# A change to a kernel

A Trainium2 kernel in Tile. Each change is traced through the code before it is run; then its result is given, and at the end why.

## The inputs

The reference program's inputs, by name, type and shape:

~~~text
L0_attn_x: float32 [4, 512, 256]
L0_attn_wq: float32 [2048, 256]
L0_attn_wk: float32 [512, 256]
L0_attn_wv: float32 [512, 256]
L0_attn_wo: float32 [256, 2048]
L0_attn_key_weights: float32 [16]
L0_ffn_router_w: float32 [256, 8]
L0_ffn_router_b: float32 [8]
L0_ffn_expert_w: float32 [8, 256, 256]
L0_ffn_expert_b: float32 [8, 256]
L0_ffn_proj_w: float32 [256, 256]
L0_ffn_proj_b: float32 [256]
L0_ffn_norm_w: float32 [256]
~~~

## The kernel

This version passes the check below.

~~~python
import math
from contextlib import ExitStack
import concourse.bass as bass
import concourse.tile as tile
from concourse import mybir
from concourse.masks import make_causal_mask, make_identity, make_upper_triangular
from concourse._compat import with_exitstack
F32 = mybir.dt.float32
I32 = mybir.dt.int32
AF = mybir.ActivationFunctionType
ALU = mybir.AluOpType
AX = mybir.AxisListType
P = 128
B = 4
S = 512
D = 256
H = 16
KV = 4
G = H // KV
HD = 128
E = 8
NC = D // P
NT = S // P
HALF = HD // 2
BL = 32
NB = P // BL
GB = 2
NK = GB * NT
SLOTS = 2 * NK + E - 1
PAIRS = (SLOTS + 1) // 2
EH = E // 2
LN_EPS = 1e-5
RMS_EPS = 1e-6
LOWEST = -3.0e38
@with_exitstack
def macaron_kernel(ctx: ExitStack, tc: tile.TileContext, x, wq, wk, wv, wo, key_weights, router_w, router_b,
                   expert_w, expert_b, proj_w, proj_b, norm_w, cos, sin, ramp, out):
    nc = tc.nc
    const = ctx.enter_context(tc.tile_pool(name="const", bufs=1))
    work = ctx.enter_context(tc.tile_pool(name="work", bufs=2))
    small = ctx.enter_context(tc.tile_pool(name="small", bufs=3))
    psum = ctx.enter_context(tc.tile_pool(name="psum", bufs=2, space=bass.MemoryType.PSUM))
    dram = ctx.enter_context(tc.tile_pool(name="dram", bufs=1, space=bass.MemoryType.DRAM))
    xs = [const.tile([P, NT, D], F32, tag=f"x{b}", name=f"x{b}") for b in range(B)]
    rw = const.tile([P, NC, E], F32, tag="rw", name="rw")
    rb = const.tile([P, E], F32, tag="rb", name="rb")
    rmp = const.tile([P, E], F32, tag="rmp", name="rmp")
    pw = const.tile([P, NC, D], F32, tag="pw", name="pw")
    pb = const.tile([P, D], F32, tag="pb", name="pb")
    nw = const.tile([P, D], F32, tag="nw", name="nw")
    wq_sb = const.tile([P, NC, H * HD], F32, tag="wq", name="wq_sb")
    wk_sb = const.tile([P, NC, KV * HD], F32, tag="wk", name="wk_sb")
    wv_sb = const.tile([P, NC, KV * HD], F32, tag="wv", name="wv_sb")
    wo_sb = const.tile([P, H, D], F32, tag="wo", name="wo_sb")
    kws = const.tile([P, H], F32, tag="kws", name="kws")
    cos_sb = const.tile([P, S], F32, tag="cos", name="cos_sb")
    sin_sb = const.tile([P, S], F32, tag="sin", name="sin_sb")
    def load_x(b):
        nc.sync.dma_start(xs[b], x[b * S : (b + 1) * S, :].rearrange("(t p) d -> p t d", p=P))
    load_x(0)
    nc.scalar.dma_start(rw, router_w.rearrange("(c p) e -> p c e", p=P))
    nc.scalar.dma_start(rb, router_b.partition_broadcast(P))
    nc.scalar.dma_start(rmp, ramp.partition_broadcast(P))
    def experts(who, bias_queue):
        ews = [work.tile([P, EH, NC, D], F32, tag="turned", name=f"ew_{who}_{i}") for i in range(2)]
        eb = work.tile([P, E, D], F32, tag="prT", name=f"eb_{who}")
        for j in range(4):
            for c in range(NC):
                e = 2 * j
                nc.sync.dma_start(
                    ews[e // EH][:, e % EH : e % EH + 2, c, :],
                    expert_w[e : e + 2, c * P : (c + 1) * P, :].rearrange("e p f -> p e f"),
                )
        bias_queue.dma_start(
            eb.rearrange("p e f -> p (e f)"), expert_b.rearrange("e f -> (e f)").partition_broadcast(P)
        )
        return ews, eb
    dense = {0: experts(0, nc.scalar)}
    nc.scalar.dma_start(pw, proj_w.rearrange("(c p) f -> p c f", p=P))
    nc.scalar.dma_start(pb, proj_b.partition_broadcast(P))
    nc.scalar.dma_start(nw, norm_w.partition_broadcast(P))
    for b in range(1, B):
        load_x(b)
    nc.sync.dma_start(wk_sb, wk.rearrange("(c p) n -> p c n", p=P))
    nc.sync.dma_start(wv_sb, wv.rearrange("(c p) n -> p c n", p=P))
    nc.sync.dma_start(cos_sb, cos)
    nc.sync.dma_start(sin_sb, sin)
    nc.sync.dma_start(kws, key_weights.partition_broadcast(P))
    nc.sync.dma_start(wq_sb, wq.rearrange("(c p) n -> p c n", p=P))
    nc.sync.dma_start(wo_sb, wo)
    wb = dram.tile([E, P, NC + 1, D], F32, tag="wb", name="wb")
    for i in range(2):
        nc.sync.dma_start(
            wb[i * EH : (i + 1) * EH, :, :NC, :].rearrange("e p c f -> p e (c f)"),
            dense[0][0][i].rearrange("p e c f -> p e (c f)"),
        )
    nc.sync.dma_start(wb[:, :, NC, :].rearrange("e p f -> p e f"), dense[0][1])
    ident = const.tile([P, P], F32, tag="ident", name="ident")
    make_identity(nc, ident)
    mask = const.tile([P, S], F32, tag="mask", name="mask")
    nc.gpsimd.memset(mask[:, : S - P], 0.0)
    make_causal_mask(nc, mask[:, S - P :], mask_val=LOWEST)
    mhalf = const.tile([P, NT], F32, tag="mhalf", name="mhalf")
    nc.gpsimd.memset(mhalf, -0.5)
    before = const.tile([P, P], F32, tag="before", name="before")
    make_upper_triangular(nc, before, val=1.0, diag=False)
    ones = const.tile([P, P], F32, tag="ones", name="ones")
    nc.gpsimd.memset(ones, 1.0)
    tri = const.tile([P, E, E], F32, tag="tri", name="tri")
    nc.gpsimd.memset(tri, 1.0)
    nc.gpsimd.affine_select(
        out=tri, in_=tri, compare_op=ALU.is_gt, fill=0.0, base=0, pattern=[[1, E], [-1, E]], channel_multiplier=0
    )
    count = const.tile([P, P], F32, tag="count", name="count")
    nc.gpsimd.iota(count, pattern=[[1, P]], base=0, channel_multiplier=0, allow_small_or_imprecise_dtypes=True)
    tens = const.tile([P, NK], F32, tag="tens", name="tens")
    nc.gpsimd.iota(tens, pattern=[[P, NK]], base=0, channel_multiplier=0, allow_small_or_imprecise_dtypes=True)
    token = const.tile([P, NK], F32, tag="token", name="token")
    nc.gpsimd.iota(token, pattern=[[P, NK]], base=0, channel_multiplier=1, allow_small_or_imprecise_dtypes=True)
    nc.gpsimd.tensor_scalar_mul(nw, nw, 0.5)
    nc.gpsimd.tensor_scalar_mul(kws, kws, 1.0 / math.sqrt(HD))
    def layernorm(b, xn, who):
        mv = small.tile([P, NT, 2], F32, tag="mv", name=f"mv_{who}")
        rstd = small.tile([P, NT], F32, tag="rstd", name=f"rstd_{who}")
        for t in range(NT):
            st = small.tile([P, nc.vector.BN_STATS_DIM], F32, tag="st", name=f"st_{who}_{t}")
            nc.vector.bn_stats(st, xs[b][:, t, :])
            nc.vector.bn_aggr(mv[:, t, :], st)
        nc.gpsimd.tensor_scalar_add(rstd, mv[:, :, 1], LN_EPS)
        nc.gpsimd.tensor_tensor(rstd, rstd, mhalf, ALU.pow)
        yield
        for t in range(NT):
            nc.vector.tensor_scalar(
                xn[:, t, :], xs[b][:, t, :], mv[:, t, 0:1], rstd[:, t : t + 1], ALU.subtract, ALU.mult
            )
        yield
    def transposed(xn, xnT, who):
        for c in range(NC):
            pt = psum.tile([P, S], F32, tag="pt", name=f"ptx_{who}_{c}")
            for t in range(NT):
                nc.tensor.transpose(pt[:, t * P : (t + 1) * P], xn[:, t, c * P : (c + 1) * P], ident)
            nc.scalar.copy(xnT[:, c, :], pt)
    def ffn_route(f, b, group=None):
        who = f"f{f}_{b}"
        k = NT * (b - group.first) if group else 0
        if group:
            xn = work.tile([P, NT, D], F32, tag="xf", name=f"xn_{who}", bufs=1)
            xnT = work.tile([P, NC, S], F32, tag="xfT", name=f"xnT_{who}", bufs=1)
        else:
            both = work.tile([P, 2, NT * D], F32, tag="v", name=f"xn_{who}")
            xn = both[:, 0, :].rearrange("p (t d) -> p t d", d=D)
            xnT = both[:, 1, :].rearrange("p (c s) -> p c s", s=S)
        yield from layernorm(b, xn, who)
        transposed(xn, xnT, who)
        if group:
            rows = slice(k * P, (k + NT) * P)
            nc.gpsimd.dma_start(group.xn[rows, :].rearrange("(t p) d -> p t d", p=P), xn)
        yield
        pl = psum.tile([P, NT, E], F32, tag="pj", name=f"pl_{who}")
        for t in range(NT):
            for c in range(NC):
                nc.tensor.matmul(
                    pl[:, t, :], xnT[:, c, t * P : (t + 1) * P], rw[:, c, :], start=(c == 0), stop=(c == NC - 1)
                )
        yield
        def st8(n):
            return small.tile([P, NT, E], F32, tag=n, name=f"{n}_{who}", bufs=1)
        def st1(n):
            return small.tile([P, NT], F32, tag=n, name=f"{n}_{who}", bufs=1)
        def wide(a):
            return a.unsqueeze(2).to_broadcast([P, NT, E])
        ramp_b = rmp.unsqueeze(1).to_broadcast([P, NT, E])
        def pick(values, n):
            top, last = st1(f"top{n}"), st1(f"last{n}")
            hit = group.hits[:, n - 1, k : k + NT, :] if group else st8(f"hit{n}")
            nc.vector.tensor_reduce(top, values, AX.X, ALU.max)
            nc.vector.tensor_tensor(hit, values, wide(top), ALU.is_equal)
            nc.vector.tensor_tensor(hit, hit, ramp_b, ALU.mult)
            nc.vector.tensor_reduce(last, hit, AX.X, ALU.max)
            nc.vector.tensor_tensor(hit, hit, wide(last), ALU.is_equal)
            return top, hit
        lg, rest = st8("lg"), st8("rest")
        nc.vector.tensor_tensor(lg, pl, rb.unsqueeze(1).to_broadcast([P, NT, E]), ALU.add)
        top1, hit1 = pick(lg, 1)
        nc.vector.scalar_tensor_tensor(rest, hit1, LOWEST, lg, ALU.mult, ALU.add)
        top2, hit2 = pick(rest, 2)
        e2, w1 = st1("e2"), st1("w1")
        nc.vector.tensor_tensor(e2, top2, top1, ALU.subtract)
        nc.scalar.activation(e2, e2, AF.Exp)
        for t in range(NT):
            nc.gpsimd.tensor_tensor(xn[:, t, :], xn[:, t, :], pb, ALU.add)
        yield
        nc.vector.tensor_scalar_add(w1, e2, 1.0)
        nc.vector.reciprocal(w1, w1)
        if group:
            nc.vector.tensor_scalar_mul(group.w[:, 0, k : k + NT], w1, 0.5)
            nc.vector.tensor_tensor(group.w[:, 1, k : k + NT], e2, group.w[:, 0, k : k + NT], ALU.mult)
            nc.vector.tensor_tensor(group.both[:, k : k + NT, :], hit1, hit2, ALU.add)
            for i in range(k, k + NT):
                nc.gpsimd.tensor_tensor(group.above[:, i + 1, :], group.above[:, i, :], group.both[:, i, :], ALU.add)
            nc.gpsimd.dma_start(group.res[rows, :].rearrange("(t p) d -> p t d", p=P), xn)
            return
        fw = st8("fw")
        nc.vector.tensor_tensor(e2, e2, w1, ALU.mult)
        nc.vector.tensor_tensor(hit1, hit1, wide(w1), ALU.mult)
        nc.vector.tensor_tensor(hit2, hit2, wide(e2), ALU.mult)
        nc.vector.tensor_tensor(fw, hit1, hit2, ALU.add)
        dense_routed[f, b] = xn, xnT, fw
    def ffn_experts(f, b, t, routed, weights):
        _, xnT, fw = routed
        ews, eb = weights
        who = f"f{f}_{b}_{t}"
        acc = work.tile([P, 2, D], F32, tag="ga", name=f"acc_{who}")[:, 0, :]
        for j in range(E // 2):
            ph = psum.tile([P, 2, D], F32, tag="sc", name=f"ph_{who}_{j}", bufs=3)
            i = 2 * j % EH
            for c in range(NC):
                nc.tensor.matmul(
                    ph, xnT[:, c, t * P : (t + 1) * P], ews[2 * j // EH][:, i : i + 2, c, :],
                    start=(c == 0), stop=(c == NC - 1),
                )
            h = work.tile([P, 2, D], F32, tag="h", name=f"h_{who}_{j}")
            nc.vector.tensor_tensor(h, ph, eb[:, 2 * j : 2 * j + 2, :], ALU.add)
            s = work.tile([P, 2, D], F32, tag="tb", name=f"s_{who}_{j}", bufs=3)
            nc.scalar.activation(s, h, AF.Silu)
            for i in range(2):
                e = 2 * j + i
                if e == 0:
                    nc.vector.tensor_scalar_mul(acc, s[:, i, :], fw[:, t, 0:1])
                else:
                    nc.vector.scalar_tensor_tensor(acc, s[:, i, :], fw[:, t, e : e + 1], acc, ALU.mult, ALU.add)
        return acc
    class Group:
        def __init__(self, f, first):
            self.f, self.first = f, first
            self.xn = dram.tile([NK * P, D], F32, tag=f"xn{f}", name=f"xn_dram{f}")
            self.res = dram.tile([NK * P, D], F32, tag=f"res{f}", name=f"res{f}")
            self.rows = dram.tile([SLOTS * P, D], F32, tag=f"rows{f}", name=f"rows{f}")
            def kept(shape, n, dtype=F32):
                return small.tile(shape, dtype, tag=n, name=f"{n}_{f}", bufs=1)
            self.hits = kept([P, 2, NK, E], "hits")
            self.both = kept([P, NK, E], "both")
            self.above = kept([P, NK + 1, E], "above")
            self.w = kept([P, 2, NK], "w")
            self.slot = kept([P, 2, NK], "slot", I32)
            self.source = kept([P, SLOTS], "source", I32)
            self.expert = kept([1, SLOTS], "expert", I32)
            nc.gpsimd.memset(self.above[:, 0, :], 0.0)
    def ffn_slots(g):
        f = g.f
        def tmp(shape, n, dtype=F32):
            return small.tile(shape, dtype, tag=n, name=f"{n}_{f}", bufs=1)
        def wide(shape, n):
            return work.tile(shape, F32, tag="pr", name=f"{n}_{f}", bufs=5)
        rank = psum.tile([P, NK + 1, E], F32, tag="pj", name=f"rank_{f}")
        nc.tensor.matmul(rank[:, :NK, :], ones, g.above[:, :NK, :], start=True, stop=False)
        nc.tensor.matmul(rank[:, :NK, :], before, g.both, start=False, stop=True)
        nc.tensor.matmul(rank[:, NK, :], ones, g.above[:, NK, :], start=True, stop=True)
        yield
        more = wide([P, E, NK], "more")
        nc.vector.tensor_tensor(
            more, rank[:, NK, :].unsqueeze(2).to_broadcast([P, E, NK]),
            tens.unsqueeze(1).to_broadcast([P, E, NK]), ALU.is_gt,
        )
        tiles, base = tmp([P, E], "tiles"), tmp([P, E], "base")
        nc.vector.tensor_reduce(tiles, more, AX.X, ALU.add)
        sums = wide([P, E, E], "lower")
        nc.vector.tensor_tensor(sums, tiles.unsqueeze(1).to_broadcast([P, E, E]), tri, ALU.mult)
        nc.vector.tensor_reduce(base, sums, AX.X, ALU.add)
        pos = wide([P, NK, E], "pos")
        nc.vector.scalar_tensor_tensor(
            pos, base.unsqueeze(1).to_broadcast([P, NK, E]), float(P), rank[:, :NK, :], ALU.mult, ALU.add
        )
        sel = wide([P, 2, NK, E], "sel")
        for i in range(2):
            nc.vector.tensor_tensor(sel[:, i], g.hits[:, i], pos, ALU.mult)
        slot = tmp([P, 2, NK], "slotf")
        nc.vector.tensor_reduce(slot, sel, AX.X, ALU.add)
        nc.vector.tensor_copy(g.slot, slot)
        yield
        upto = wide([P, SLOTS, E], "upto")[0:1]
        nc.vector.tensor_tensor(
            upto, base[0:1, :].unsqueeze(1).to_broadcast([1, SLOTS, E]),
            count[0:1, :SLOTS].unsqueeze(2).to_broadcast([1, SLOTS, E]), ALU.is_le,
        )
        number = tmp([P, SLOTS], "number")[0:1]
        nc.vector.tensor_reduce(number, upto, AX.X, ALU.add)
        nc.vector.tensor_scalar_add(g.expert, number, -1.0)
        tile_i, place_i = tmp([P, 2, NK], "tilei", I32), tmp([P, 2, NK], "placei", I32)
        nc.vector.tensor_single_scalar(tile_i, g.slot, 7, ALU.logical_shift_right)
        nc.vector.tensor_single_scalar(place_i, g.slot, P - 1, ALU.bitwise_and)
        tile_f, place_f = tmp([P, 2, NK], "tilef"), tmp([P, 2, NK], "placef")
        nc.vector.tensor_copy(tile_f, tile_i)
        nc.vector.tensor_copy(place_f, place_i)
        yield
        source = psum.tile([P, SLOTS], F32, tag="pt", name=f"source_{f}")
        for i in range(2):
            inn = work.tile([P, NK, SLOTS], F32, tag="h", name=f"inn_{f}_{i}")
            nc.vector.tensor_tensor(
                inn, count[:, :SLOTS].unsqueeze(1).to_broadcast([P, NK, SLOTS]),
                tile_f[:, i, :].unsqueeze(2).to_broadcast([P, NK, SLOTS]), ALU.is_equal,
            )
            nc.vector.tensor_tensor(inn, inn, token.unsqueeze(2).to_broadcast([P, NK, SLOTS]), ALU.mult)
            for j in range(GB):
                at = work.tile([P, NT, P], F32, tag="pr", name=f"at_{f}_{i}_{j}", bufs=5)
                nc.vector.tensor_tensor(
                    at, count.unsqueeze(1).to_broadcast([P, NT, P]),
                    place_f[:, i, j * NT : (j + 1) * NT].unsqueeze(2).to_broadcast([P, NT, P]), ALU.is_equal,
                )
                for t in range(NT):
                    k = j * NT + t
                    nc.tensor.matmul(
                        source, at[:, t, :], inn[:, k, :], start=(i == 0 and k == 0), stop=(i == 1 and k == NK - 1)
                    )
                yield
        nc.vector.tensor_copy(g.source, source)
    def slots_pair(g, p):
        n = min(2, SLOTS - 2 * p)
        who = f"{g.f}_{p}"
        wts = []
        xg = work.tile([P, 2, D], F32, tag="xg", name=f"xg_{who}")
        for m in range(n):
            i = 2 * p + m
            e = nc.sync.value_load(g.expert[0:1, i : i + 1], min_val=0, max_val=E - 1)
            wt = work.tile([P, 1, NC + 1, D], F32, tag="wt", name=f"wt_{who}_{m}", bufs=4)
            nc.sync.dma_start(wt, wb[bass.DynSlice(e, 1)].rearrange("e p c f -> p e c f"))
            wts.append(wt)
            nc.gpsimd.indirect_dma_start(
                xg[:, m, :], None, g.xn[:, :], bass.IndirectOffsetOnAxis(ap=g.source[:, i : i + 1], axis=0)
            )
        yield
        yield
        pt = psum.tile([P, 2, NC, P], F32, tag="pt", name=f"ptg_{who}")
        for m in range(n):
            for c in range(NC):
                nc.tensor.transpose(pt[:, m, c, :], xg[:, m, c * P : (c + 1) * P], ident)
        xT = work.tile([P, 2, NC, P], F32, tag="xT", name=f"xT_{who}", bufs=2)
        nc.scalar.copy(xT[:, :n], pt[:, :n])
        yield
        ph = psum.tile([P, 2, D], F32, tag="pt", name=f"phg_{who}")
        h = work.tile([P, 2, D], F32, tag="h", name=f"hg_{who}")
        for m in range(n):
            for c in range(NC):
                nc.tensor.matmul(ph[:, m, :], xT[:, m, c, :], wts[m][:, 0, c, :], start=(c == 0), stop=(c == NC - 1))
        for m in range(n):
            nc.vector.tensor_tensor(h[:, m, :], ph[:, m, :], wts[m][:, 0, NC, :], ALU.add)
        s = work.tile([P, 2, D], F32, tag="tb", name=f"sg_{who}", bufs=3)
        nc.scalar.activation(s[:, :n], h[:, :n], AF.Tanh, scale=0.5)
        yield
        nc.vector.scalar_tensor_tensor(h[:, :n], s[:, :n], 1.0, h[:, :n], ALU.add, ALU.mult)
        yield
        nc.sync.dma_start(g.rows[2 * p * P : (2 * p + n) * P, :].rearrange("(m p) d -> p m d", p=P), h[:, :n])
    def combine(g, k):
        who = f"{g.f}_{k}"
        ga = work.tile([P, 2, D], F32, tag="ga", name=f"ga_{who}")
        for i in range(2):
            nc.gpsimd.indirect_dma_start(
                ga[:, i, :], None, g.rows[:, :], bass.IndirectOffsetOnAxis(ap=g.slot[:, i, k : k + 1], axis=0)
            )
        yield
        yield
        yield
        acc = ga[:, 0, :]
        nc.vector.tensor_scalar_mul(acc, acc, g.w[:, 0, k : k + 1])
        nc.vector.scalar_tensor_tensor(acc, ga[:, 1, :], g.w[:, 1, k : k + 1], acc, ALU.mult, ALU.add)
        res = work.tile([P, D], F32, tag="res", name=f"res_{who}")
        nc.gpsimd.dma_start(res, g.res[k * P : (k + 1) * P, :])
        yield
        yield from ffn_finish(g.f, g.first + k // NT, k % NT, res, acc)
    def ffn_finish(f, b, t, y, acc):
        who = f"f{f}_{b}_{t}"
        pt = psum.tile([P, NC, P], F32, tag="pt", name=f"ptc_{who}")
        for c in range(NC):
            nc.tensor.transpose(pt[:, c, :], acc[:, c * P : (c + 1) * P], ident)
        accT = work.tile([P, NC, P], F32, tag="accT", name=f"accT_{who}", bufs=1)
        nc.scalar.copy(accT, pt)
        yield
        po = psum.tile([P, D], F32, tag="pj", name=f"po_{who}")
        for c in range(NC):
            nc.tensor.matmul(po, accT[:, c, :], pw[:, c, :], start=(c == 0), stop=(c == NC - 1))
        nc.vector.tensor_tensor(y, po, y, ALU.add)
        yield
        sq = work.tile([P, 2 * D], F32, tag="h", name=f"sq_{who}")[:, :D]
        ms = small.tile([P, 1], F32, tag="ms", name=f"ms_{who}")
        nc.scalar.activation(sq, y, AF.Square, accum_out=ms)
        nc.gpsimd.tensor_scalar(ms, ms, 1.0 / D, RMS_EPS, ALU.mult, ALU.add)
        nc.gpsimd.tensor_tensor(ms, ms, mhalf[:, 0:1], ALU.pow)
        yield
        nc.vector.scalar_tensor_tensor(y, y, ms, nw, ALU.mult, ALU.mult)
        nc.gpsimd.tensor_tensor(xs[b][:, t, :], xs[b][:, t, :], y, ALU.add)
        if f == 1:
            r = b * S + t * P
            queue = nc.gpsimd if b < GB else nc.sync
            queue.dma_start(out[r : r + P, :], xs[b][:, t, :])
    def rope(dst, ps, who, scale=None):
        tb = work.tile([P, S], F32, tag="tb", name=f"tb_{who}", bufs=3)
        lo, hi = slice(0, HALF), slice(HALF, HD)
        for o, i, table, t in ((slice(0, HD), slice(0, HD), cos_sb, dst), (lo, hi, sin_sb, tb), (hi, lo, sin_sb, tb)):
            if scale is None:
                nc.vector.tensor_tensor(t[o, :], ps[i, :], table[i, :], ALU.mult)
            else:
                nc.vector.scalar_tensor_tensor(t[o, :], ps[i, :], scale[i, :], table[i, :], ALU.mult, ALU.mult)
        nc.gpsimd.tensor_tensor(dst, dst, tb, ALU.add)
    def attn_prepare(b):
        who = f"a{b}"
        xn = work.tile([P, NT, D], F32, tag="xf", name=f"xn_{who}", bufs=1)
        yield from layernorm(b, xn, who)
        xnT = work.tile([P, NC, S], F32, tag="xnT", name=f"xnT_{who}")
        transposed(xn, xnT, who)
        yield
        v = work.tile([P, NT, KV * HD], F32, tag="v", name=f"v_{who}")
        for t in range(NT):
            pv = psum.tile([P, KV * HD], F32, tag="pj", name=f"pv_{who}_{t}")
            for c in range(NC):
                nc.tensor.matmul(
                    pv, xnT[:, c, t * P : (t + 1) * P], wv_sb[:, c, :], start=(c == 0), stop=(c == NC - 1)
                )
            nc.scalar.copy(v[:, t, :], pv)
            if t == 1:
                yield
        prep[b] = xnT, v
    def projected(xnT, w, h, who):
        ps = psum.tile([P, S], F32, tag="pj", name=f"pp_{who}")
        for c in range(NC):
            nc.tensor.matmul(
                ps, w[:, c, h * HD : (h + 1) * HD], xnT[:, c, :], start=(c == 0), stop=(c == NC - 1)
            )
        return ps
    def attn_k(b, kv, prep):
        kT = work.tile([P, S], F32, tag="kT", name=f"kT_{b}_{kv}")
        rope(kT, projected(prep[0], wk_sb, kv, f"k_{b}_{kv}"), f"k_{b}_{kv}")
        return kT
    def attn_q(b, h, prep):
        qT = work.tile([P, S], F32, tag="qT", name=f"qT_{b}_{h}", bufs=2 * G)
        rope(qT, projected(prep[0], wq_sb, h, f"q_{b}_{h}"), f"q_{b}_{h}", kws[:, h : h + 1])
        return qT
    def attn_scores(b, kv, ts, qs, kT):
        who = f"{b}_{kv}_{ts[0]}"
        run = sum(t + 1 for t in ts) * G * BL
        turned = work.tile([P, NB, NT * G * BL], F32, tag="turned", name=f"turned_{who}")
        first = 0
        for t in ts:
            n = (t + 1) * P
            nm = small.tile([P, G], F32, tag="nm", name=f"nm_{who}_{t}")
            sums = small.tile([P, G], F32, tag="sums", name=f"sums_{who}_{t}")
            place = turned[:, :, first * G * BL : (first + t + 1) * G * BL]
            prs = []
            for i in range(G):
                ps = psum.tile([P, S], F32, tag="sc", name=f"ps_{who}_{t}_{i}", bufs=3)
                nc.tensor.matmul(ps[:, :n], qs[i][:, t * P : n], kT[:, :n], start=True, stop=True)
                nc.vector.tensor_tensor_reduce(
                    out=ps[:, :n], in0=ps[:, :n], in1=mask[:, S - n :], scale=-1.0, scalar=-LOWEST,
                    op0=ALU.add, op1=ALU.min, accum_out=nm[:, i : i + 1],
                )
                pr = work.tile([P, S], F32, tag="pr", name=f"pr_{who}_{t}_{i}", bufs=5)
                nc.scalar.activation(
                    pr[:, :n], ps[:, :n], AF.Exp, bias=nm[:, i : i + 1], scale=-1.0, accum_out=sums[:, i : i + 1]
                )
                prs.append(pr)
            nc.vector.reciprocal(sums, sums)
            for i, pr in enumerate(prs):
                nc.scalar.mul(pr[:, :n], pr[:, :n], sums[:, i : i + 1])
                nc.vector.transpose(
                    place.rearrange("p c (j g q) -> p g j c q", g=G, q=BL)[:, i],
                    pr[:, :n].rearrange("p (j c k) -> p j c k", c=NB, k=BL),
                )
            first += t + 1
        prT = work.tile([P, NB, NT * G * BL], F32, tag="prT", name=f"prT_{who}")
        for a in range(NB):
            for c in range(NB):
                nc.sync.dma_start(
                    prT[c * BL : (c + 1) * BL, a, :run], turned[a * BL : (a + 1) * BL, c, :run]
                )
        return prT
    def attn_values(b, kv, ts, prT, v):
        oTs = []
        first = 0
        for t in ts:
            who = f"{b}_{kv}_{t}"
            po = psum.tile([P, G * P], F32, tag="po", name=f"pa_{who}", bufs=1)
            for j in range(t + 1):
                nc.tensor.matmul(
                    po.rearrange("p (a r) -> p a r", a=NB), v[:, j, kv * HD : (kv + 1) * HD],
                    prT[:, :, (first + j) * G * BL : (first + j + 1) * G * BL], start=(j == 0), stop=(j == t),
                )
            first += t + 1
            oT = work.tile([P, G, P], F32, tag="oT", name=f"oT_{who}")
            nc.scalar.copy(
                oT.rearrange("p g (a q) -> p g a q", a=NB), po.rearrange("p (a g q) -> p g a q", a=NB, g=G)
            )
            oTs.append((b, kv, t, oT))
        return oTs
    def attn_out(b, kv, t, oT):
        pw_ = psum.tile([P, D], F32, tag="pt", name=f"pw_{b}_{kv}_{t}")
        for i in range(G):
            nc.tensor.matmul(
                pw_, oT[:, i, :], wo_sb[:, kv * G + i, :], start=(i == 0), stop=(i == G - 1)
            )
        nc.vector.tensor_tensor(xs[b][:, t, :], pw_, xs[b][:, t, :], ALU.add)
    def at_once(steps):
        for _ in steps:
            pass
    def ffn_dense(f, b, weights, ahead=None):
        routed = dense_routed.pop((f, b))
        late = None
        for t in range(NT):
            acc = ffn_experts(f, b, t, routed, weights)
            if late is not None:
                at_once(ffn_finish(f, b, t - 1, routed[0][:, t - 1, :], late))
            late = acc
            if t == 1 and ahead is not None:
                at_once(ahead)
        at_once(ffn_finish(f, b, NT - 1, routed[0][:, NT - 1, :], late))
    PARTS = ((0, 1), (2,), (3,))
    NU = KV * len(PARTS)
    groups = [(b, kv) for b in range(B) for kv in range(KV)]
    units = [(g, ts) for g in range(len(groups)) for ts in PARTS]
    prep, kTs, qTs = {}, {}, {}
    def project(g, heads):
        if g >= len(groups):
            return
        b, kv = groups[g]
        for i in heads:
            if i == 0:
                kTs[g] = attn_k(b, kv, prep[b])
            qTs[g, i] = attn_q(b, kv * G + i, prep[b])
    prTs = {}
    def score(n):
        if n < len(units):
            g, ts = units[n]
            prTs[n] = attn_scores(*groups[g], ts, [qTs[g, i] for i in range(G)], kTs[g])
    dense_routed = {}
    at_once(ffn_route(0, 0))
    ffn_dense(0, 0, dense[0], ffn_route(0, 1))
    ffn_dense(0, 1, dense[0], attn_prepare(0))
    project(0, range(G))
    score(0)
    project(1, (0,))
    score(1)
    PLACES = 4
    begin = {}
    def at(place, steps):
        begin.setdefault(place, []).append(steps)
    def routed_ffn(f, first, routes, slots):
        def route(b):
            if f not in gs:
                gs[f] = Group(f, first)
            yield from ffn_route(f, b, gs[f])
        def later(steps, *args):
            yield from steps(gs[f], *args)
        for b, place in zip((first, first + 1), routes):
            at(place, route(b))
        at(slots, later(ffn_slots))
        place = slots + 8
        for p in range(PAIRS):
            at(place + 2 * p, later(slots_pair, p))
        place += 2 * PAIRS + 5
        for k in range(NK):
            at(place + 3 * k, later(combine, k))
    gs = {}
    L = PLACES * NU
    routed_ffn(0, 2, (0, 4), 10)
    routed_ffn(1, 0, (L + 20, 2 * L + 6), 2 * L + 14)
    for b in range(1, B):
        at(b * L - 24, attn_prepare(b))
    at(3 * L + 32, ffn_route(1, 2))
    running = []
    def place(i):
        running.extend(begin.get(i, ()))
        for steps in list(running):
            if next(steps, "done") == "done":
                running.remove(steps)
    waiting = []
    for n, (g, ts) in enumerate(units):
        b, kv = groups[g]
        place(PLACES * n)
        part = PARTS.index(ts)
        project(g + (2 if part == 2 else 1), ((1, 2), (3,), (0,))[part])
        place(PLACES * n + 1)
        score(n + 2)
        place(PLACES * n + 2)
        for w in waiting:
            attn_out(*w)
        place(PLACES * n + 3)
        waiting = attn_values(b, kv, ts, prTs.pop(n), prep[b][1])
    dense[1] = experts(1, nc.sync)
    for w in waiting:
        attn_out(*w)
    ffn_dense(1, B - 2, dense[1], ffn_route(1, B - 1))
    ffn_dense(1, B - 1, dense[1])
def kernel(**inputs):
    import numpy as np
    import concourse.bacc as bacc
    from concourse.bass_utils import run_bass_kernel_spmd
    def given(name):
        return np.asarray(inputs["L0_" + name])
    def rows(a):
        return np.ascontiguousarray(a.T)
    inv_freq = np.float32(1.0) / np.power(np.float32(10000.0), np.arange(HALF, dtype=np.float32) / np.float32(HALF))
    ang = inv_freq[:, None] * np.arange(S, dtype=np.float32)[None, :]
    cos, sin = np.cos(ang), np.sin(ang)
    arrays = {
        "x": np.ascontiguousarray(given("attn_x").reshape(B * S, D)),
        "wq": rows(given("attn_wq")),
        "wk": rows(given("attn_wk")),
        "wv": rows(given("attn_wv")),
        "wo": np.ascontiguousarray(given("attn_wo").T.reshape(H, HD, D).transpose(1, 0, 2)),
        "key_weights": given("attn_key_weights"),
        "router_w": given("ffn_router_w"),
        "router_b": given("ffn_router_b"),
        "expert_w": given("ffn_expert_w"),
        "expert_b": given("ffn_expert_b"),
        "proj_w": given("ffn_proj_w"),
        "proj_b": given("ffn_proj_b"),
        "norm_w": given("ffn_norm_w"),
        "cos": np.concatenate([cos, cos]).astype(np.float32),
        "sin": np.concatenate([sin, -sin]).astype(np.float32),
        "ramp": np.arange(E, 0, -1).astype(np.float32),
    }
    nc = bacc.Bacc("TRN2", target_bir_lowering=False, num_devices=1)
    args = [
        nc.dram_tensor(f"in_{name}_dram", a.shape, mybir.dt.from_np(a.dtype), kind="ExternalInput").ap()
        for name, a in arrays.items()
    ]
    out = nc.dram_tensor("out_0_dram", (B * S, D), F32, kind="ExternalOutput").ap()
    with tile.TileContext(nc) as tc:
        macaron_kernel(tc, *args, out)
    r = run_bass_kernel_spmd(nc, [{f"in_{name}_dram": a for name, a in arrays.items()}], core_ids=[0])
    return r.results[0]["out_0_dram"].reshape(B, S, D)
~~~

## The check

Each version is built for the chip and then run in the instruction-level simulator with its race detector on. The run must end, and the outputs must be finite and agree with the reference within bounds. A version can fail by a data race, a semaphore race, a deadlock, NaN or inf, wrong values, a read of memory that it has not written, or a refusal by the build. The simulator fills memory that was never written with NaN and refuses most reads of bytes that still belong to an earlier tile. Tile gives a tile its slot at its first write; tiles of one tag take their slots in the order in which the code first writes them, while other ready work may be reordered; a deadlock over slots is found when the kernel is built.

## Change 1, to the kernel above

~~~diff
--- before.py
+++ after.py
@@ -318,7 +318,7 @@
         n = min(2, SLOTS - 2 * p)
         who = f"{g.f}_{p}"
         wts = []
-        xg = work.tile([P, 2, D], F32, tag="xg", name=f"xg_{who}")
+        xg = work.tile([P, 2, D], F32, tag="xg", name=f"xg_{who}", bufs=3)
         for m in range(n):
             i = 2 * p + m
             e = nc.sync.value_load(g.expert[0:1, i : i + 1], min_val=0, max_val=E - 1)
~~~

### Trace

1. The diff has one hunk, in `slots_pair`. The tile `xg` (pool `work`, tag "xg", shape [P, 2, D] F32) gets `bufs=3` in place of the pool default of 2. No index, engine, PSUM bank or semaphore line is altered.

2. Uses of the tag: `xg` is written by `nc.gpsimd.indirect_dma_start(xg[:, m, :], ...)` and read by `nc.tensor.transpose(pt[:, m, c, :], xg[:, m, c * P : (c + 1) * P], ident)`. Pair p=0 takes slot 0, p=1 slot 1, p=2 slot 2, p=3 slot 0 after pair 0's transposes. The last pair, p=11, has n = min(2, 23-22) = 1, and only m=0 is written and read. Every read follows its write under the same name.

3. Could rotation over three slots deadlock? Pairs start two places apart and transpose at their third step, so in the order in which the code writes the uses at most two are live. A third slot only loosens the release dependency, and no later tile waits on anything new. This closes.

4. Is there space? One slot is 2*256*4 = 2048 bytes per partition. SBUF holds a lot already, so the total has to be formed. Constants: NC=2, NT=4, NK=8, SLOTS=23, PAIRS=12.

5. Pool `const`, one buffer each:
   - xs 4*4096 = 16384; wq 16384; wo 16384; wk 4096; wv 4096: 57344.
   - pw 2048, pb 1024, nw 1024, cos 2048, sin 2048, mask 2048: 10240, running 67584.
   - ident, before, ones, count at 512 each: 2048, running 69632.
   - tri 256, rw 64, kws 64, rb 32, rmp 32, tens 32, token 32, mhalf 16: 528.
   - Sum 70160.

6. Pool `work`, by tag at the largest tile:
   - turned 8192*2 = 16384; prT 8192*2 = 16384; v 8192*2 = 16384: 49152.
   - xf 4096, xfT 4096: running 57344.
   - ga 2048*2, h 2048*2 (`inn` is only 8*23*4 = 736): 8192, running 65536.
   - tb 2048*3 = 6144; pr 2048*5 = 10240: running 81920.
   - wt 3*256*4 = 3072, times 4 = 12288: running 94208.
   - xT 4096, res 1024*2 = 2048, accT 1024: running 101376.
   - xnT 4096*2 = 8192, kT 4096, qT 2048*8 = 16384, oT 4096: running 134144.
   - xg was 4096, giving 138240; it is now 6144, giving 140288.

7. Pool `small`, unpadded:
   - mv 32*3 = 96, rstd 16*3 = 48, st about 24*3 = 72 (taking six values for `BN_STATS_DIM`), nm 48, sums 48, ms 12: 324.
   - lg, rest, hit1, hit2, fw at 128: 640. top1, last1, top2, last2, e2, w1 at 16: 96.
   - Group: hits 512, both 256, above 288, w 64, slot 64, source 92, expert 92: 1368. `expert` has one partition but its bytes are reserved across all.
   - tiles 32, base 32, slotf 64, number 92, tilei, placei, tilef, placef 64 each: 476.
   - Sum 2904.

8. Totals: before, 70160 + 138240 + 2904 = 211304 bytes. After, 213352 bytes. The Trainium skill's SBUF page gives 224 KiB active per partition on trn2, less 16 KiB for the DMA descriptor scratch, so about 208 KiB, or 212992 bytes. The old version fits with 1688 bytes over; the new one exceeds it by 360. Rounding each small slot up to 32 bytes adds roughly 376 bytes: 211680 before and 213728 after, which again fits before and overflows after, by 736.

9. Does any tag share hide bytes? The pools all stay open to the end through `ctx.enter_context`, so none of their space is recycled between pools. Tags such as "ga", "h", "tb" and "pr" were already merged at their maximum. The uncertain `st` term moves the total by only a few dozen bytes. PSUM: pt 2, pj 2, sc 3, po 1 make 8 banks, untouched.

10. Weighing: ordering and initialisation of the third slot are sound, yet the extra 2048 bytes meet a margin of under 1.7 KiB. That is decided at allocation, on every schedule, before any instruction runs. The forecast is a build refusal for lack of SBUF space; the remaining doubt is the exact usable limit, which the skill states as approximate.

Verdict before the run: the build refuses it (chance of passing: 5 in 100).

### Result

The version was refused by the build.

~~~text
ValueError: Not enough space for pool "small" with 3.1875 kb per partition, max_allocated=0 in MemoryType.SB. There was 2.3125 kb per partition left
  Pool allocated at kernel.py:41
  line 627, in kernel: macaron_kernel(tc, *args, out)
~~~

## Trying a fix

Steps 8 and 10 found this overflow. The message puts `small` at 3.1875 kb against 2.3125 kb left, 0.875 kb (896 bytes) short. The third `xg` slot costs 2048 bytes; a repair must free 896. `xT` can give 2048: its uses in successive pairs never overlap.

~~~diff
--- before.py
+++ after.py
@@ -335,5 +335,5 @@
             for c in range(NC):
                 nc.tensor.transpose(pt[:, m, c, :], xg[:, m, c * P : (c + 1) * P], ident)
-        xT = work.tile([P, 2, NC, P], F32, tag="xT", name=f"xT_{who}", bufs=2)
+        xT = work.tile([P, 2, NC, P], F32, tag="xT", name=f"xT_{who}", bufs=1)
         nc.scalar.copy(xT[:, :n], pt[:, :n])
         yield
~~~

`work` returns to 138240 bytes, so `small` should find 4.3125 kb for its 3.1875 kb. The risk is a slot cycle on `xT`: pair p writes it two places after its start and reads it at three, while pair p+1 writes it at four. The matmuls that release the slot therefore precede the next copy in program order and wait on nothing later. No value changes. Chance of passing: 95 in 100.

The patched version passed the check.

The run confirms that one `xT` slot frees enough for the third `xg` slot and that neither rotation deadlocks in this build; the patched version was not run on a chip. The patch cures the fault. It gives up an overlap: pair p+1's copy into `xT` must now wait for pair p's matmuls. So "never overlap" holds for the order in which the code writes the uses, not for engine time under two slots.

## Why change 1 failed

The deciding rule is in the message: a pool must fit in the space left in SBUF. All pools are entered on `ctx` and stay open, so a slot added in `work` is taken from what `small` can get. Before the change, the pool default of two slots for `xg` left 1152 bytes to spare, less than one 2048-byte slot.

On a chip. The build refuses this version, so no program exists and nothing reaches a chip.

The trace in hindsight. The cause named is the real one, and step 8, resting on the sums of steps 5 to 7, decided it. False figures in step 8: "fits with 1688 bytes over" and "exceeds it by 360", where the message implies 1152 to spare and 896 short; with rounding the step gives "by 736", also 160 too few. The tag sums themselves recount correctly. Rounding each `small` slot up to 32 bytes adds 360 to the 2904 of step 7 and gives exactly the message's 3264, from which the rounding is inferred; the other 16 of the 376 belong to `mhalf`. The missing 160 bytes lie in the usable limit, which the message puts at about 212832 bytes if the rounded sums hold, against the assumed 212992; what takes them is not printed. Step 3's rotation over three slots did run in the patched version, which passed the check.

To carry over. When a change adds a slot to a tag in a kernel near the SBUF limit, add up all pools that are open together, with each slot rounded up to a multiple of 32 bytes, and compare the added slot with the spare bytes.
